# A change to a kernel

A Trainium2 kernel in raw Bass for eight cores. Each change is traced through the code before it is run; then its result is given, and at the end why.

## The inputs

From the reference program:

~~~python
kernel_name = 'mk_adj_ffn_d1_adj_r2_69e2d6'
~~~

The reference program's inputs, by name, type and shape, before any split over the cores:

~~~text
x: float32 [8, 1024, 256]
adj: int32 [8, 1024, 1024]
L0_gnn_attn_w: float32 [3, 512]
L0_gnn_attn_b: float32 [3]
L0_gnn_W1: float32 [3, 256, 1024]
L0_gnn_b1: float32 [3, 1024]
L0_gnn_W2: float32 [3, 1024, 256]
L0_gnn_b2: float32 [3, 256]
L0_gnn_g1: float32 [3, 256]
L0_gnn_beta1: float32 [3, 256]
L0_gnn_g2: float32 [3, 256]
L0_gnn_beta2: float32 [3, 256]
L0_ffn_ln_g: float32 [256]
L0_ffn_ln_b: float32 [256]
L0_ffn_attn_w: float32 [256, 256]
L0_ffn_attn_b: float32 [256]
L0_ffn_gate_w: float32 [8, 256]
L0_ffn_fc1_w: float32 [8, 1024, 256]
L0_ffn_fc1_b: float32 [8, 1024]
L0_ffn_fc2_w: float32 [8, 256, 1024]
L0_ffn_fc2_b: float32 [8, 256]
L0_ffn_next_w: float32 [256, 256]
L0_ffn_next_b: float32 [256]
~~~

## The kernel

This version passes the check below. Parts that the changes do not touch are left out, as marked.

~~~python
from contextlib import ExitStack
import concourse.bass as bass
from concourse import mybir
P = 128
F32 = mybir.dt.float32
BF16 = mybir.dt.bfloat16
F16 = mybir.dt.float16
I32 = mybir.dt.int32
ALU = mybir.AluOpType
ACT = mybir.ActivationFunctionType
CORES = 8
EPS = 1e-5
SLOPE = 0.2
NOT_NBR = 2.0 ** 100
LEAST = -(2.0 ** 120)
W_SCALE, IN_SCALE = 2.0 ** 8, 2.0 ** 4
def adj_ffn_kernel(nc, x, adj, attn_rows, attn_b, w1, w2, bias1, b2_rows, rows, norm_cols, ffn_cols, out_cols,
                   attn_w, next_w, eye, out):
    N, D = x.shape
    NT = N // P
    L = attn_rows.shape[0]
    KD = D // P
    STAGES = w1.shape[0]
    HID = w1.shape[2]
    KH = HID // P
    UR = 4
    U = UR * P
    HALVES = NT // UR
    GNN = L * HALVES
    W_SLOTS = 3
    HID_BANKS = 4
    W_CHUNK, W_BUFS = 1024, 4
    W1_CHUNKS = KD * HID // W_CHUNK
    CHUNKS = 2 * W1_CHUNKS
    assert HALVES == 2 and STAGES == L + HALVES and N == NT * P
    with ExitStack() as ctx:
        def sb(name, shape, dt=F32):
            return ctx.enter_context(nc.sbuf_tensor(name, shape, dt))
        def sem(name):
            return ctx.enter_context(nc.semaphore(name))
        X = sb("X", [P, NT, D + 1])
# ... lines 42 to 50 left out
        row_s = sb("row_s", [P, L, 4, D])
# ... lines 52 to 75 left out
        G = sb("G", [P, NT])
        H = sb("H", [P, NT])
# ... lines 78 to 83 left out
        NORMS = 4
# ... lines 85 to 110 left out
        agg = [ctx.enter_context(nc.psum_tensor(f"agg{i}", [P, 512], F32)) for i in range(UR)]
        ff = [ctx.enter_context(nc.psum_tensor(f"ff{i}", [P, 512], F32)) for i in range(2)]
        work = [ctx.enter_context(nc.psum_tensor(f"work{i}", [P, 512], F32)) for i in range(2)]
# ... lines 114 to 119 left out
        def hid_bank(u, k):
            if u < GNN:
                return ((work[0], work[1], agg[2], agg[3]), (work[0], agg[0], agg[1], work[1]))[u % HALVES][k % HID_BANKS]
            return ((work[0], work[1], agg[2], agg[3]), (work[0], work[1], agg[0], agg[1]))[u - GNN][k % HID_BANKS]
        def nbr_bank(it):
            return (agg[0], agg[1], agg[3], agg[0])[it] if it < UR else work[0]
        x_loaded = [sem(f"x_loaded{i}") for i in range(HALVES)]
        adj_loaded = [sem(f"adj_loaded{i}") for i in range(NT)]
# ... lines 128 to 147 left out
        var_ready = [sem(f"var_ready{i}") for i in range(NORMS + 1)]
        rstd_ready = [sem(f"rstd_ready{i}") for i in range(NORMS + 1)]
        shift_ready = [sem(f"shift_ready{i}") for i in range(NORMS + 1)]
        START = NORMS
        xn_ready = [sem(f"xn_ready{i}") for i in range(HALVES)]
        s_ready = sem("s_ready")
        s_done = sem("s_done")
        s_again = sem("s_again")
        k_dots_done = sem("k_dots_done")
        rows_scaled = sem("rows_scaled")
        dots_done = sem("dots_done")
        cols_ready = sem("cols_ready")
        guard_ready = sem("guard_ready")
        near_guard = sem("near_guard")
        near_h_bcast = sem("near_h_bcast")
        near_bcast = sem("near_bcast")
        near_h_copied = sem("near_h_copied")
        near_agg_done = sem("near_agg_done")
        drop_ready = sem("drop_ready")
        factor_ready = sem("factor_ready")
        near_moved = sem("near_moved")
        h_bcast = sem("h_bcast")
        bcast_done = sem("bcast_done")
        h_copied = sem("h_copied")
        t_ready = sem("t_ready")
        masked = sem("masked")
        dve_masked = sem("dve_masked")
        probs_ready = sem("probs_ready")
        agg_done = sem("agg_done")
        agg_moved = sem("agg_moved")
        h_ready = sem("h_ready")
        turn_done = sem("turn_done")
        hT_scaled = sem("hT_scaled")
        hT_high = sem("hT_high")
        hT_low = sem("hT_low")
        eb_ready = sem("eb_ready")
        w_high = sem("w_high")
        w_split = sem("w_split")
        hid_done = sem("hid_done")
        gelu_done = sem("gelu_done")
        hid_high = sem("hid_high")
        hid_low = sem("hid_low")
        sums_done = sem("sums_done")
        ff_moved = sem("ff_moved")
        z_ready = sem("z_ready")
        x_ready = sem("x_ready")
        betas_doubled = sem("betas_doubled")
        residual_ready = sem("residual_ready")
        n1_ready = sem("n1_ready")
        front_ready = sem("front_ready")
        front_done = sem("front_done")
        front_moved = sem("front_moved")
        attn_done = sem("attn_done")
        xa_split = sem("xa_split")
        yT_ready = sem("yT_ready")
        next_done = sem("next_done")
        o_gelu = sem("o_gelu")
        out_ready = sem("out_ready")
        table_loaded = sem("table_loaded")
        dve_step = sem("dve_step")
        pool_step = sem("pool_step")
        assert L == 3
        block = ctx.enter_context(nc.Block())
        def splits(l):
            return ((0, CHUNKS + W1_CHUNKS), (CHUNKS + W1_CHUNKS, 3 * CHUNKS), (3 * CHUNKS, 4 * CHUNKS),
                    (4 * CHUNKS, STAGES * CHUNKS))[l]
        DVE_MASKS = [((0,) if l == 0 else (), (3, 6) if l == 0 else (3,))[half] for l in range(L) for half in range(HALVES)]
        def masks_before(u, t, by_dve):
            by = lambda v, n: sum((i in DVE_MASKS[v]) == by_dve for i in range(n))
            return sum(by(v, NT) for v in range(u)) + by(u, t + 1)
        OUT_COLS = (((0, U),), ((0, U // 2), (U // 2, U)))
        y_bank = (ff, work)
        next_bank = ((agg[2], agg[3]), (agg[0], agg[1]))
        def half_rows(tensor, half):
            return tensor[half * U:(half + 1) * U, :].rearrange("(p q) d -> p q d", q=UR)
        def tile_cols(row, t):
            half, q = divmod(t, UR)
            return row[:, half * U:(half + 1) * U].rearrange("p (x q) -> p q x", q=UR)[:, q]
        @block.sync
        def _(sp):
            def load_chunk(c):
                s, i = divmod(c, CHUNKS)
                if c >= W_BUFS:
                    sp.wait_ge(w_split, c - W_BUFS + 1)
                if i < W1_CHUNKS:
                    k = W_CHUNK // HID
                    src = w1[s].rearrange("(k p) n -> p k n", p=P)[:, i * k:(i + 1) * k]
                else:
                    k = W_CHUNK // D
                    src = w2[s].rearrange("(k p) n -> p k n", p=P)[:, (i - W1_CHUNKS) * k:(i - W1_CHUNKS + 1) * k]
                sp.dma_start(chunk[:, c % W_BUFS].rearrange("p (k n) -> p k n", k=k), src).then_inc(chunk_in[c % W_BUFS], 16)
            sp.dma_start(x_raw[:, 0:UR], half_rows(x, 0)).then_inc(x_loaded[0], 16)
            sp.dma_start(x_raw[:, UR:NT], half_rows(x, 1)).then_inc(x_loaded[1], 16)
            for t in range(NT):
                half, q = divmod(t, UR)
                sp.dma_start(adj_in[:, (t + UR) % NT], half_rows(adj, half)[:, q]).then_inc(adj_loaded[t], 16)
            for dst, src in ((b2_rows_in, b2_rows.partition_broadcast(P)), (row_s[:], rows.partition_broadcast(P))):
                sp.dma_start(dst, src).then_inc(rows_in, 16)
            sp.dma_start(attn_row[:, 1:L], attn_rows[1:L].partition_broadcast(P)).then_inc(later_rows_in, 16)
# ... lines 247 to 252 left out
            for c in range(CHUNKS, (STAGES - 1) * CHUNKS):
                load_chunk(c)
            sp.wait_ge(guard_ready, GNN)
            for half in range(HALVES):
                sp.dma_start(x_in[:, half * UR:(half + 1) * UR], half_rows(x, half)).then_inc(xin_loaded, 16)
            for c in range((STAGES - 1) * CHUNKS, STAGES * CHUNKS):
                load_chunk(c)
            for f in range(HALVES):
                for i, (a, b) in enumerate(OUT_COLS[f]):
                    for n in range(KD):
                        sp.wait_ge(out_ready, (f + i) * KD + n + 1)
# ... lines 264 to 266 left out
        def _(pool):
            steps = [0]
            def step(ins):
                steps[0] += 1
                ins.then_inc(pool_step, 1)
                pool.wait_ge(pool_step, steps[0])
            def power(kind, a, b, count):
                which = kind % NORMS
                pool.wait_ge(var_ready[kind], count)
                step(pool.tensor_tensor(var_e[:, which, a:b], mv[:, which, a:b, 1], eps_row[:, a:b], ALU.add))
                pool.tensor_tensor(rstd[:, which, a:b], var_e[:, which, a:b], neg_half[:, a:b], ALU.pow)\
                    .then_inc(rstd_ready[kind], 1)
            def second_power(u, r):
                t = u % HALVES * UR + r
                power(1, t, t + 1, u * UR + r + 1)
                pool.wait_ge(rstd_ready[1], u * UR + r + 1)
                pool.tensor_scalar(shift[:, 1, t:t + 1], mv[:, 1, t, 0:1], rstd[:, 1, t:t + 1], -1.0, ALU.mult, ALU.mult)\
                    .then_inc(shift_ready[1], 1)
            def front_power(kind, r):
                power(kind, r, r + 1, r + 1)
            def own_edge(it):
                pool.wait_ge(nbr_made, it + 1)
                own = tile_cols(nbr[:, it], it)
                pool.tensor_tensor(own, own, off_diag[:], ALU.mult).then_inc(nbr_ready, 1)
            def mask(u, t):
                l, half = divmod(u, HALVES)
                if t in DVE_MASKS[u]:
                    return
                if l == 0:
                    pool.wait_ge(nbrt_ready, (half + 1) * UR)
                pool.wait_ge(t_ready, u * NT + t + 1)
                pool.tensor_tensor(prob[:, 1 - half, t], prob[:, 1 - half, t], nbr_t[:, t, half * U:(half + 1) * U], ALU.subtract)\
                    .then_inc(masked, 1)
            def add_b2(u, r):
                l, half = divmod(u, HALVES)
                t = half * UR + r
                pool.wait_ge(turn_done, (u + 1) * KD)
                step(pool.tensor_tensor(h[:, t], h[:, t], row_s[:, l, 0], ALU.mult))
                pool.tensor_tensor(h[:, t], h[:, t], row_s[:, l, 1], ALU.add).then_inc(eb_ready, 1)
            def affine(u, r):
                l, half = divmod(u, HALVES)
                t = half * UR + r
                pool.wait_ge(z_ready, u * UR + r + 1)
                ins = pool.tensor_tensor(X[:, t, 0:D], h[:, t], row_s[:, l, 2], ALU.mult)
                if l < L - 1:
                    ins.then_inc(x_ready, 1)
                else:
                    step(ins)
                    pool.tensor_tensor(X[:, t, 0:D], X[:, t, 0:D], x_in[:, t], ALU.add).then_inc(x_ready, 1)
            def weight_rows():
                pool.wait_ge(rows_in, 2 * 16)
                for i in range(L):
                    step(pool.tensor_tensor(row_s[:, i, 1], row_s[:, i, 1], b2_rows_in[:, i], ALU.add))
            def scaled_rows():
                pool.wait_ge(later_rows_in, 16)
                pool.wait_ge(k_dots_done, 1)
                for i in range(1, L):
                    pool.tensor_tensor(attn_row[:, i], attn_row[:, i], row_s[:, i - 1, 2].unsqueeze(1).to_broadcast([P, 2, D]), ALU.mult)\
                        .then_inc(rows_scaled, 1)
            def residual(u, r):
                l, half = divmod(u, HALVES)
                t = half * UR + r
                pool.wait_ge(x_ready, u * UR + r + 1)
                if u == r == 0:
                    pool.wait_ge(betas_doubled, 1)
                pool.tensor_tensor(h[:, t], X[:, t, 0:D], row_s[:, l, 3], ALU.add).then_inc(residual_ready, 1)
            pool.memset(neg_half[:], -0.5).then_inc(norm_consts, 1)
            pool.memset(eps_row[:], EPS).then_inc(norm_consts, 1)
# ... lines 335 to 337 left out
            pool.tensor_copy(ident16[:], ident[:]).then_inc(ident_ready, 1)
            step(pool.tensor_scalar(off_diag[:], ident[:], -1.0, 1.0, ALU.mult, ALU.add))
            power(START, UR, NT, 2)
            for it in range(NT - 1):
                own_edge(it)
            for l in range(L):
                A, B = HALVES * l, HALVES * l + 1
                for t in range(UR if l else 0, NT):
                    mask(A, t)
                    if l and t == UR:
# ... lines 348 to 354 left out
                    residual(A - 1, 1)
                for r in range(UR):
                    power(0, r, r + 1, A * UR + r + 1)
                if l:
                    residual(A - 1, 2)
                    residual(A - 1, 3)
                for r in range(UR):
                    power(0, UR + r, UR + r + 1, B * UR + r + 1)
                    if l == 0 and r == 1:
                        weight_rows()
                    if l == L - 1 and r % 2:
                        pool.wait_ge(xin_loaded, HALVES * 16)
                        for t in range(UR + 2) if r == 1 else range(UR + 2, NT):
                            step(pool.tensor_tensor(x_in[:, t], x_in[:, t], row_s[:, l, 3], ALU.add))
                if l == 0:
                    scaled_rows()
                    pool.tensor_tensor(row_s[:, 0:L - 1, 3], row_s[:, 0:L - 1, 3], row_s[:, 0:L - 1, 3], ALU.add)\
                        .then_inc(betas_doubled, 1)
                for r in range(UR):
                    add_b2(A, r)
                if l < L - 1:
                    for r in range(UR):
                        second_power(A, r)
                        add_b2(B, r)
                    for r in range(UR):
                        affine(A, r)
                        residual(A, r)
                    for do, r in ((second_power, 0), (mask, 0), (mask, 1), (second_power, 1), (affine, 0), (second_power, 2), (affine, 1),
                                  (second_power, 3), (mask, 2), (affine, 2), (mask, 3)):
                        do(B + 1 if do is mask else B, r)
                else:
                    second_power(A, 0)
                    for r in range(1, UR):
                        second_power(A, r)
                        affine(A, r - 1)
                    affine(A, UR - 1)
                    front_power(2, 0)
                    add_b2(B, 0)
                    front_power(2, 1)
                    front_power(3, 0)
                    add_b2(B, 1)
                    front_power(2, 2)
                    front_power(3, 1)
                    add_b2(B, 2)
                    front_power(2, 3)
                    front_power(3, 2)
                    add_b2(B, 3)
                    front_power(3, 3)
            for kind, r in ((1, 0), (1, 1), (0, 0), (1, 2), (0, 1), (2, 0), (1, 3), (0, 2), (2, 1), (3, 0), (0, 3), (3, 1),
                            (2, 2), (2, 3), (3, 2), (3, 3)):
                if kind == 0:
                    affine(GNN - 1, r)
                elif kind == 1:
                    second_power(GNN - 1, r)
                else:
                    power(kind, UR + r, UR + r + 1, UR + r + 1)
        @block.vector
        def _(dve):
            steps = [0]
            junk_steps = [0, 0]
            junks = [0]
            def step(ins):
                steps[0] += 1
                ins.then_inc(dve_step, 1)
                return steps[0]
            def need(n):
                dve.wait_ge(dve_step, n)
            def reduce(in0, in1, op0, op1, start, accum):
                junks[0] += 1
                slot = junks[0] % 2
                if junk_steps[slot]:
                    need(junk_steps[slot])
                n = in0.shape[-1]
                junk_steps[slot] = step(dve.tensor_tensor_reduce(junk[:, slot, 0:n], in0, in1, 1.0, start, op0, op1, accum))
                return junk_steps[slot]
            def ask_rstd(kind, t, src, done=True):
                which = kind % NORMS
                need(step(dve.bn_stats(stats[:, which, t], src)))
                ins = dve.bn_aggr(mv[:, which, t], stats[:, which, t])
                if done:
                    ins.then_inc(var_ready[kind], 1)
            def make_shift(kind, a, b):
                which = kind % NORMS
                dve.scalar_tensor_tensor(shift[:, which, a:b], mv[:, which, a:b, 0], -1.0, rstd[:, which, a:b], ALU.mult, ALU.mult)\
                    .then_inc(shift_ready[kind], 1)
            def columns(l, half):
                a, b = half * UR, (half + 1) * UR
                dve.wait_ge(s_ready, l * NT + b)
                step(dve.scalar_tensor_tensor(s8[:, a:b], s_ij[:, a:b, 1], 1.0 - SLOPE, zero_row[:, a:b], ALU.mult, ALU.add))
                step(dve.scalar_tensor_tensor(s2[:, a:b], s_ij[:, a:b, 1], SLOPE, zero_row[:, a:b], ALU.mult, ALU.add))
                dve.scalar_tensor_tensor(c8[:, a:b], s_ij[:, a:b, 0], attn_bias[:, l:l + 1], rise_row[:, a:b], ALU.add, ALU.mult)\
                    .then_inc(cols_ready, 1)
            def row_max(l, half, it):
# ... lines 448 to 452 left out
                dve.wait_ge(s_done, l * HALVES + half + 1)
                s_row = (h_bank if again else s_bank[half])[:, 0:U]
                if half:
                    need(first_max[it])
                n = reduce(s_row, nbr[:, it, half * U:(half + 1) * U], ALU.subtract, ALU.max,
                           u_half[:, 0, it:it + 1] if half else LEAST, u_half[:, half, it:it + 1])
                if not half:
                    first_max[it] = n
            first_max = [0] * NT
            LATE_ROWS = (range(UR, NT), range(UR + 2, NT), range(UR + 2, NT))
            def make_guard(a, b, um, g, h, done):
                c = c8[:, a:b]
                need(steps[0])
                step(dve.scalar_tensor_tensor(g_part[:, a:b], um, -SLOPE, c, ALU.mult, ALU.add))
                need(step(dve.scalar_tensor_tensor(h_part[:, a:b], um, -1.0, c, ALU.mult, ALU.subtract)))
                step(dve.scalar_tensor_tensor(g, um, -1.0, g_part[:, a:b], ALU.mult, ALU.min))
                dve.scalar_tensor_tensor(h, um, -SLOPE, h_part[:, a:b], ALU.mult, ALU.min).then_inc(done, 1)
            def guard(u):
                a, b = u % HALVES * UR, (u % HALVES + 1) * UR
                dve.wait_ge(cols_ready, u + 1)
                make_guard(a, b, u_half[:, 1, a:b], G[:, a:b], H[:, a:b], guard_ready)
                if u >= HALVES and u % HALVES == 0:
                    need(steps[0])
                    dve.tensor_tensor(G_drop[:], G[:, a:b], near_G[:], ALU.subtract).then_inc(drop_ready, 1)
            def guard_near(l):
                dve.wait_ge(cols_ready, l * HALVES + 1)
                make_guard(0, UR, u_half[:, 0, 0:UR], near_G[:], near_H[:], near_guard)
            def scores(u, t):
                l, half = divmod(u, HALVES)
                bank = g_bank[half]
                if l and half == 0 and t < UR:
                    bank = near_g_bank
                    if t == 0:
                        dve.wait_ge(near_bcast, l)
                        dve.wait_ge(near_h_copied, l)
                        dve.wait_ge(cols_ready, l * HALVES + 1)
                elif t == (UR if l and half == 0 else 0):
                    dve.wait_ge(bcast_done, u + 1)
                    dve.wait_ge(h_copied, u + 1)
                    dve.wait_ge(cols_ready, (l + 1) * HALVES if u else 1)
                if u == 0 and t == UR:
                    dve.wait_ge(cols_ready, HALVES)
                dve.scalar_tensor_tensor(prob[:, 1 - half, t], bank[:, 0:U], s8[:, t:t + 1], H_row[:, half], ALU.add, ALU.max)\
                    .then_inc(t_ready, 1)
                if t in DVE_MASKS[u]:
                    if u < HALVES:
                        dve.wait_ge(nbrt_ready, (half + 1) * UR)
                    dve.wait_ge(t_ready, u * NT + t + 1)
                    dve.tensor_tensor(prob[:, 1 - half, t], prob[:, 1 - half, t], nbr_t[:, t, half * U:(half + 1) * U], ALU.subtract)\
                        .then_inc(dve_masked, 1)
            def first_sums(u, rows):
                l, half = divmod(u, HALVES)
                near = l and half == 0
                done = {}
                for r in rows:
                    dve.wait_ge(agg_done, u * UR + r + 1)
                    if near:
                        dve.wait_ge(near_moved, (l - 1) * UR + r + 1)
                        dve.wait_ge(factor_ready, l)
                        done[r] = step(dve.scalar_tensor_tensor(near_sum[:, r], near_sum[:, r], factor[:, r:r + 1],
                                                                sum_bank[half][r][:, 0:D + 1], ALU.mult, ALU.add))
                sums = [near_sum[:, r] if near else sum_bank[half][r] for r in range(UR)]
                tile = [half * UR + r for r in range(UR)]
                for r in rows:
                    if near:
                        need(done[r])
                    done[r] = step(dve.reciprocal(rden[:, tile[r]:tile[r] + 1], sums[r][:, D:D + 1]))
                for r in rows:
                    need(done[r])
                    if l:
                        dve.wait_ge(residual_ready, (l - 1) * NT + tile[r] + 1)
                    dve.scalar_tensor_tensor(h[:, tile[r]], sums[r][:, 0:D], rden[:, tile[r]:tile[r] + 1],
                                             h[:, tile[r]] if l else X[:, tile[r], 0:D],
                                             ALU.mult, ALU.add).then_inc(agg_moved, 1)
                for r in rows:
                    dve.wait_ge(agg_moved, u * UR + r + 1)
                    done[r] = step(dve.bn_stats(stats[:, 0, tile[r]], h[:, tile[r]]))
                for r in rows:
                    need(done[r])
                    dve.bn_aggr(mv[:, 0, tile[r]], stats[:, 0, tile[r]]).then_inc(var_ready[0], 1)
            def first_shift(u, r):
                dve.wait_ge(rstd_ready[0], u * UR + r + 1)
                t = u % HALVES * UR + r
                make_shift(0, t, t + 1)
            def turned_low(u, d):
                l, half = divmod(u, HALVES)
                dve.wait_ge(hT_high, u * KD + d + 1)
                dve.tensor_tensor(inT[:, half, 1, d], turn_bank[half][d][:, 0:U], inT[:, half, 0, d], ALU.subtract).then_inc(hT_low, 1)
            def hidden_low(u, k):
                dve.wait_ge(hid_high, u * KH + k + 1)
                dve.tensor_tensor(hid[:, k, 1], hid_bank(u, k)[:, 0:U], hid[:, k, 0], ALU.subtract).then_inc(hid_low, 1)
            def split_low(c):
                s, i = divmod(c, CHUNKS)
                w, i = divmod(i, W1_CHUNKS)
                a, b = i * W_CHUNK, (i + 1) * W_CHUNK
                high, low = [(w1s, w2s)[w][:, s % W_SLOTS, j].rearrange("p k n -> p (k n)")[:, a:b] for j in range(2)]
                dve.wait_ge(w_high, c + 1)
                dve.scalar_tensor_tensor(low, chunk[:, c % W_BUFS], W_SCALE, high, ALU.mult, ALU.subtract).then_inc(w_split, 1)
            def second_sum(u, r):
                l, half = divmod(u, HALVES)
                t = half * UR + r
                n = u * UR + r + 1
                dve.wait_ge(sums_done, n)
                dve.wait_ge(eb_ready, n)
                dve.scalar_tensor_tensor(h[:, t], ff[r % 2][:, 0:D], 1.0 / W_SCALE, h[:, t], ALU.mult, ALU.add)\
                    .then_inc(ff_moved, 1)
            def second_stats(u, r):
                l, half = divmod(u, HALVES)
                t = half * UR + r
                dve.wait_ge(ff_moved, u * UR + r + 1)
                n = step(dve.bn_stats(stats[:, 1, t], h[:, t]))
                if l + 1 < L:
                    reduce(h[:, t], attn_row[:, l + 1, 1], ALU.mult, ALU.add, 0.0, s_raw[:, t, 1:2])
                need(n)
                dve.bn_aggr(mv[:, 1, t], stats[:, 1, t]).then_inc(var_ready[1], 1)
                if l + 1 < L:
                    reduce(h[:, t], attn_row[:, l + 1, 0], ALU.mult, ALU.add, 0.0, s_raw[:, t, 0:1])
                    need(steps[0])
                    dve.scalar_tensor_tensor(s_mid[:, t], neg_sum[:, l + 1], mv[:, 1, t, 0:1], s_raw[:, t], ALU.mult, ALU.add)\
                        .then_inc(dots_done, 1)
            def near_scores(l):
                n = (HALVES * l + 1) * UR
                dve.wait_ge(dots_done, n)
                dve.wait_ge(rstd_ready[1], n)
                dve.tensor_tensor(s_ij[:, 0:UR], s_mid[:, 0:UR], rstd[:, 1, 0:UR].unsqueeze(2).to_broadcast([P, UR, 2]), ALU.mult)\
                    .then_inc(s_ready, UR)
            def front_stats(f, r):
                dve.wait_ge(x_ready, (GNN - HALVES + f) * UR + r + 1)
                ask_rstd(2, f * UR + r, X[:, f * UR + r, 0:D])
            def front_first(f, r):
                t = f * UR + r
                dve.wait_ge(rstd_ready[2], t + 1)
                dve.tensor_scalar(h[:, t], X[:, t, 0:D], mv[:, 2, t, 0:1], rstd[:, 2, t:t + 1], ALU.subtract, ALU.mult)\
                    .then_inc(n1_ready, 1)
                dve.wait_ge(n1_ready, t + 1)
                ask_rstd(3, t, h[:, t])
            def front_shift(f, r):
                t = f * UR + r
                dve.wait_ge(rstd_ready[3], t + 1)
                make_shift(3, t, t + 1)
            def front_second(f, r):
                t = f * UR + r
                dve.wait_ge(rstd_ready[3], t + 1)
                dve.tensor_scalar(z2[:, t], h[:, t], mv[:, 3, t, 0:1], rstd[:, 3, t:t + 1], ALU.subtract, ALU.mult)\
                    .then_inc(front_ready, 1)
            def attention_out(f):
                for d in range(KD):
                    dve.wait_ge(attn_done, f * KD + d + 1)
                    dve.wait_ge(front_moved, f * 3 * KD + d + 1)
                    n = step(dve.scalar_tensor_tensor(xfT[:, d], work[d][:, 0:U], ffn_col[:, 2, d:d + 1], xfT[:, d],
                                                      ALU.add, ALU.add))
                    need(n)
                    need(step(dve.tensor_scalar(inT[:, f, 0, d], xfT[:, d], IN_SCALE, None, ALU.mult)))
                    dve.scalar_tensor_tensor(inT[:, f, 1, d], xfT[:, d], IN_SCALE, inT[:, f, 0, d], ALU.mult, ALU.subtract)\
                        .then_inc(xa_split, 1)
            def output(f):
                dve.wait_ge(front_moved, (f + 1) * 3 * KD)
                for i, (a, b) in enumerate(OUT_COLS[f]):
                    for n in range(KD):
                        dve.wait_ge(o_gelu, (f + i) * KD + n + 1)
                        dve.tensor_tensor(oT[:, f, n, a:b], oT[:, f, n, a:b], x1T[:, f, n, a:b], ALU.add).then_inc(out_ready, 1)
            def score_rows(part):
                if part == 0:
                    dve.wait_ge(rows_in, 2 * 16)
                    dve.wait_ge(later_rows_in, 16)
                    for i in range(1, L):
                        for w in range(2):
                            reduce(row_s[:, i - 1, 3], attn_row[:, i, w], ALU.mult, ALU.add, 0.0, k_dot[:, i, w:w + 1])
                    need(steps[0])
                    dve.tensor_tensor(attn_bias[:, 1:L], attn_bias[:, 1:L], k_dot[:, 1:L, 0], ALU.add).then_inc(k_dots_done, 1)
                if part == 2:
                    dve.wait_ge(rows_scaled, L - 1)
                    dve.wait_ge(k_dots_done, 1)
                    step(dve.tensor_reduce(neg_sum[:, 1:L], attn_row[:, 1:L], mybir.AxisListType.X, ALU.add))
                if part == 3:
                    need(steps[0])
                    step(dve.tensor_tensor(attn_bias[:, 1:L], attn_bias[:, 1:L], k_dot[:, 1:L, 1], ALU.add))
                    need(step(dve.tensor_scalar(neg_sum[:, 1:L], neg_sum[:, 1:L], -1.0, None, ALU.mult)))
                    need(step(dve.tensor_scalar(attn_bias8[:, 1:L], attn_bias[:, 1:L], 1.0 - SLOPE, None, ALU.mult)))
            def start_dots(w, a, b):
                for t in range(a, b):
                    reduce(x_raw[:, t], attn_row[:, 0, w], ALU.mult, ALU.add, 0.0, s_raw[:, t, w:w + 1])
            def start_shift(half):
                dve.wait_ge(rstd_ready[START], half + 1)
                make_shift(START, half * UR, (half + 1) * UR)
            def start_scores(w, a, b):
                need(steps[0])
                need(step(dve.scalar_tensor_tensor(s_mid[:, a:b, w], mv[:, 0, a:b, 0], neg_sum[:, 0, w:w + 1], s_raw[:, a:b, w],
                                                   ALU.mult, ALU.subtract)))
                dve.wait_ge(rstd_ready[START], HALVES)
                return dve.scalar_tensor_tensor(s_ij[:, a:b, w], s_mid[:, a:b, w], -1.0, rstd[:, 0, a:b], ALU.mult, ALU.mult)
# ... lines 644 to 670 left out
            for l in range(L):
                A, B = HALVES * l, HALVES * l + 1
                chunks = iter(range(*splits(l)))
                if l == 0:
# ... lines 675 to 679 left out
                    start_dots(0, UR, NT)
                    need(step(start_scores(0, UR, NT)))
                    columns(0, 1)
                    scores(A, 0)
# ... lines 684 to 691 left out
                    score_rows(0)
                else:
                    late = LATE_ROWS[l]
                    for it in range(UR):
# ... lines 696 to 710 left out
                if l == 0:
                    dve.wait_ge(consts_in, 6 * 16)
                    dve.tensor_scalar(norm_col[:], norm_col[:], IN_SCALE, None, ALU.mult).then_inc(cols_scaled, 1)
                first_sums(A, (0, 1))
                first_sums(A, (2, 3))
                for r in range(UR):
                    first_shift(A, r)
                first_sums(B, (0, 1))
                if l == 0:
                    split_low(next(chunks))
                    split_low(next(chunks))
                if 0 < l < L - 1:
                    split_low(next(chunks))
                first_shift(B, 0)
                first_shift(B, 1)
                for d in range(KD):
                    turned_low(A, d)
                first_sums(B, (2, 3))
                if l == 0:
                    split_low(next(chunks))
                for k in range(KH):
                    hidden_low(A, k)
                    if k < 2:
                        first_shift(B, 2 + k)
                    if l and 2 <= k < (5, 6)[l - 1]:
                        split_low(next(chunks))
                    elif l == 0 and k == 2:
                        split_low(next(chunks))
                    elif l == 0 and k in (4, 6):
                        score_rows(k // 2)
                turned_low(B, 0)
                for r in range(UR):
                    second_sum(A, r)
                    second_stats(A, r)
                    if r == 1:
                        turned_low(B, 1)
                    if l < 2 and r == 1:
                        split_low(next(chunks))
                if l + 1 < L:
                    near_scores(l)
                    columns(l + 1, 0)
                for k in range(KH):
                    hidden_low(B, k)
                    if l + 1 == L:
                        for do, r in (((front_stats, 0),), ((front_stats, 1),), ((front_first, 0), (front_stats, 2)), ((front_first, 1),),
                                      ((front_stats, 3),), ((front_first, 2),), ((front_first, 3),), ())[k]:
                            do(0, r)
                        if k == KH - 1:
                            for r in range(UR - 1):
                                front_shift(0, r)
                        continue
                    if k == 1:
                        split_low(next(chunks))
                    for it in ((), (), (), (0,), (1, 2), (3,), (UR,), (UR + 1,))[k]:
                        row_max(l + 1, 0, it)
                        if it == UR - 1:
                            guard_near(l + 1)
                if l + 1 == L:
                    front_shift(0, UR - 1)
                if l + 1 < L:
                    scores(HALVES * (l + 1), 0)
                for r in range(UR):
                    second_sum(B, r)
                    second_stats(B, r)
                    if l + 1 < L and r in (0, UR - 1):
                        scores(HALVES * (l + 1), 1 if r == 0 else 2)
                    elif l + 1 == L and r == 3:
                        front_stats(1, 0)
                    if l + 1 == L and r == 2:
                        attention_out(0)
                if l + 1 < L:
                    scores(HALVES * (l + 1), UR - 1)
            front_first(1, 0)
            front_stats(1, 1)
            for k, steps_between in enumerate((((front_first, 1),), ((front_stats, 2),), ((front_second, 0), (front_stats, 3)),
                                               ((front_first, 2), (front_second, 1)), ((front_first, 3),), ((front_second, 2),),
                                               ((front_second, 3),), ())):
                hidden_low(GNN, k)
                for do, r in steps_between:
                    do(1, r)
            chunks = iter(range(*splits(L)))
            for c in range(W1_CHUNKS):
                split_low(next(chunks))
            attention_out(1)
            for c in chunks:
                split_low(c)
            for k in range(KH):
                hidden_low(GNN + 1, k)
                if k == 1:
                    output(0)
            output(1)
        @block.scalar
        def _(act):
            tables = [0]
            def table(function):
                if tables[0]:
                    act.wait_ge(table_loaded, tables[0])
                act.activation(act_tick[:], tick_in[:], function).then_inc(table_loaded, 1)
                tables[0] += 1
            def normalise(kind, count, dst, src, t, done):
                which = kind % NORMS
                act.wait_ge(shift_ready[kind], count)
                act.activation(dst, src, ACT.Identity, scale=rstd[:, which, t:t + 1], bias=shift[:, which, t:t + 1])\
                    .then_inc(done, 1)
            def start_norm(t):
                normalise(START, t // UR + 1, X[:, t, 0:D], x_raw[:, t], t, xn_ready[t // UR])
            def neighbours(it):
                act.wait_ge(adj_loaded[it], 16)
                act.activation(nbr[:, it], adj_in[:, (it + UR) % NT], ACT.Relu, scale=-NOT_NBR, bias=far_col[:, 0:1]).then_inc(nbr_made, 1)
            def neighbours_turned(it):
                act.wait_ge(nbrt_done, it + 1)
                src = nbr_bank(it)[:, :].bitcast(BF16).rearrange("p (t n) -> p t n", n=P)
                act.activation(nbr_t[:, :, it * P:(it + 1) * P], src, ACT.Copy).then_inc(nbrt_ready, 1)
            def copy_h(u):
                act.wait_ge(h_bcast, u + 1)
                if u >= HALVES and u % HALVES == 0:
                    act.wait_ge(t_ready, u * NT + UR)
                act.activation(H_row[:, u % HALVES], h_bank[:, 0:U], ACT.Copy).then_inc(h_copied, 1)
            def far_scores(l, r):
                t, n = UR + r, (HALVES * l + 1) * UR + r + 1
                act.wait_ge(dots_done, n)
                act.wait_ge(rstd_ready[1], n)
                act.activation(s_ij[:, t], s_mid[:, t], ACT.Copy, scale=rstd[:, 1, t:t + 1]).then_inc(s_ready, 1)
            def far_columns(l):
                act.wait_ge(s_ready, (l + 1) * NT)
                act.activation(s8[:, UR:NT], s_ij[:, UR:NT, 1], ACT.Copy, scale=1.0 - SLOPE)
                act.activation(s2[:, UR:NT], s_ij[:, UR:NT, 1], ACT.Copy, scale=SLOPE)
                act.activation(c8[:, UR:NT], s_ij[:, UR:NT, 0], ACT.Identity, scale=1.0 - SLOPE, bias=attn_bias8[:, l:l + 1])\
                    .then_inc(cols_ready, 1)
            def copy_near_h(l):
                act.wait_ge(near_h_bcast, l)
                act.activation(H_row[:, 0], near_h_bank[:, 0:U], ACT.Copy).then_inc(near_h_copied, 1)
            def make_factor(l):
                act.wait_ge(drop_ready, l)
                act.activation(factor[:], G_drop[:], ACT.Exp).then_inc(factor_ready, 1)
            def move_near(l, r):
                act.wait_ge(near_agg_done, (l - 1) * UR + r + 1)
                act.activation(near_sum[:, r], agg[r][:, 0:D + 1], ACT.Copy).then_inc(near_moved, 1)
            def exps(u, t):
                by_dve = t in DVE_MASKS[u]
                act.wait_ge(dve_masked if by_dve else masked, masks_before(u, t, by_dve))
                act.activation(prob[:, 1 - u % HALVES, t], prob[:, 1 - u % HALVES, t], ACT.Exp, bias=s2[:, t:t + 1])\
                    .then_inc(probs_ready, 1)
            def first_norm(u, r):
                t = u % HALVES * UR + r
                normalise(0, u * UR + r + 1, h[:, t], h[:, t], t, h_ready)
            def second_norm(u, r):
                t = u % HALVES * UR + r
                if u < GNN - HALVES:
                    act.wait_ge(dots_done, u * UR + r + 1)
                normalise(1, u * UR + r + 1, h[:, t], h[:, t], t, z_ready)
            def turned(u):
                l, half = divmod(u, HALVES)
                for d in range(KD):
                    bank = turn_bank[half][d][:, 0:U]
                    act.wait_ge(turn_done, u * KD + d + 1)
                    act.activation(bank, bank, ACT.Identity, scale=norm_col[:, l, 0, d:d + 1], bias=norm_col[:, l, 1, d:d + 1])\
                        .then_inc(hT_scaled, 1)
                    act.wait_ge(hT_scaled, u * KD + d + 1)
                    act.activation(inT[:, half, 0, d], bank, ACT.Copy).then_inc(hT_high, 1)
            def gelu(u, k):
                n = u * KH + k
                stage = u // HALVES if u < GNN else L + u - GNN
                bank = hid_bank(u, k)[:, 0:U]
                act.wait_ge(hid_done, n + 1)
                act.activation(bank, bank, ACT.Gelu, bias=bias1s[:, stage, k:k + 1],
                               scale=1.0 / (W_SCALE * IN_SCALE)).then_inc(gelu_done, 1)
            def hidden_high(u, k):
                n = u * KH + k
                act.wait_ge(gelu_done, n + 1)
                act.activation(hid[:, k, 0], hid_bank(u, k)[:, 0:U], ACT.Copy).then_inc(hid_high, 1)
            def hidden(u, k):
                if k == KH - 1:
                    hidden_high(u, k - 1)
                gelu(u, k)
                if 0 < k < KH - 1:
                    hidden_high(u, k - 1)
                if k == KH - 1:
                    hidden_high(u, k)
            def split_high(c):
                s, i = divmod(c, CHUNKS)
                w, i = divmod(i, W1_CHUNKS)
                high = (w1s, w2s)[w][:, s % W_SLOTS, 0].rearrange("p k n -> p (k n)")[:, i * W_CHUNK:(i + 1) * W_CHUNK]
                act.wait_ge(chunk_in[c % W_BUFS], (c // W_BUFS + 1) * 16)
                act.activation(high, chunk[:, c % W_BUFS], ACT.Copy, scale=W_SCALE).then_inc(w_high, 1)
            def front_second(f, r):
                t = f * UR + r
                normalise(3, t + 1, z2[:, t], h[:, t], t, front_ready)
            def front_moves(f, a, b):
                for i in range(a, b):
                    which, d = divmod(i, KD)
                    act.wait_ge(front_done, f * 3 * KD + i + 1)
                    if which == 0:
                        act.activation(xfT[:, d], agg[d][:, 0:U], ACT.Copy).then_inc(front_moved, 1)
                    elif which == 1:
                        act.activation(nT[:, d], agg[2 + d][:, 0:U], ACT.Identity, scale=ffn_col[:, 0, d:d + 1],
                                       bias=ffn_col[:, 1, d:d + 1]).then_inc(front_moved, 1)
                    else:
                        act.activation(x1T[:, f, d], agg[d][:, 0:U], ACT.Copy).then_inc(front_moved, 1)
            def expert_out(f, d, i=0):
                a, b = OUT_COLS[f][i]
                act.wait_ge(sums_done, GNN * UR + (f + i) * KD + d + 1)
                act.activation(yT[:, d, a:b], y_bank[i][d][:, 0:b - a], ACT.Identity, scale=1.0 / W_SCALE, bias=out_col[:, f, d:d + 1])\
                    .then_inc(yT_ready, 1)
            def last_gelu(f, i=0):
                a, b = OUT_COLS[f][i]
                for n in range(KD):
                    act.wait_ge(next_done, (f + i) * KD + n + 1)
                    act.activation(oT[:, f, n, a:b], next_bank[i][n][:, 0:b - a], ACT.Gelu, bias=out_col[:, HALVES, n:n + 1])\
                        .then_inc(o_gelu, 1)
# ... lines 921 to 937 left out
            for l in range(L):
                A, B = HALVES * l, HALVES * l + 1
# ... lines 940 to 1039 left out
        def _(pe):
            def turn_neighbours(it):
                pe.wait_ge(nbr_ready, it + 1)
                if it == UR - 1 or it > UR:
                    pe.wait_ge(nbrt_ready, it if it > UR else 1)
                bank = nbr_bank(it)[:, :].bitcast(BF16)
                for t in range(NT):
                    ins = pe.transpose(bank[:, t * P:(t + 1) * P], tile_cols(nbr[:, it], t), ident16[:])
                ins.then_inc(nbrt_done, 1)
            def fill(count):
                for i in range(count):
                    pe.matmul(g_bank[0][:, 0:U], ident16[:], nbr[:, i % 2, 0:U], start=True, stop=True)
            def s_rows(l, half, a=0, b=UR):
                for r in range(a, b):
                    t = half * UR + r
                    pe.wait_ge(s_ready, l * NT + t + 1)
                    ins = pe.transpose(tile_cols(s_bank[half][:, 0:U], r), s_ij[:, t, 1:2].to_broadcast([P, P]), ident[:])
                if b == UR:
                    ins.then_inc(s_done, 1)
            def s_rows_again(l):
                pe.wait_ge(h_copied, HALVES * l + 1)
                for r in range(UR):
                    ins = pe.transpose(tile_cols(h_bank[:, 0:U], r), s_ij[:, r, 1:2].to_broadcast([P, P]), ident[:])
                ins.then_inc(s_again, 1)
# ... lines 1064 to 1077 left out
            def broadcast_near(l):
                pe.wait_ge(near_guard, l)
                pe.wait_ge(hT_low, l * HALVES * KD)
                pe.wait_ge(hid_low, (l * HALVES - 1) * KH + KH - 2)
                for bank, col, done in ((near_h_bank, near_H, near_h_bcast), (near_g_bank, near_G, near_bcast)):
                    for r in range(UR):
                        ins = pe.transpose(bank[:, r * P:(r + 1) * P], col[:, r:r + 1].to_broadcast([P, P]), ident[:])
                    ins.then_inc(done, 1)
# ... lines 1086 to 1108 left out
            def turn(u):
                half = u % HALVES
                pe.wait_ge(agg_moved, (u + 1) * UR)
                for d in range(KD):
                    for r in range(UR):
                        t = half * UR + r
                        if d == 0:
                            pe.wait_ge(h_ready, u * UR + r + 1)
                        ins = pe.transpose(turn_bank[half][d][:, r * P:(r + 1) * P], h[:, t, d * P:(d + 1) * P], ident[:])
                    ins.then_inc(turn_done, 1)
            PARTS = ((0, 0), (1, 0), (0, 1))
            def hidden(u, k):
# ... lines 1121 to 1123 left out
                if k == 0:
                    pe.wait_ge(w_split, stage * CHUNKS + W1_CHUNKS)
                    if u >= GNN:
                        pe.wait_ge(xa_split, (u - GNN + 1) * KD)
                if k >= HID_BANKS:
                    pe.wait_ge(hid_low, n - HID_BANKS + 1)
                if u == GNN + 1 and k == 2:
                    pe.wait_ge(front_moved, HALVES * 3 * KD)
                for i, j in PARTS:
                    for d in range(KD):
                        if k == 0 and u < GNN:
                            pe.wait_ge(hT_low if j else hT_high, u * KD + d + 1)
                        ins = pe.matmul(hid_bank(u, k)[:, 0:U], w1s[:, slot, i, d, k * P:(k + 1) * P], inT[:, half, j, d],
                                        start=(d == 0 and i + j == 0), stop=(d == KD - 1 and j == 1))
                ins.then_inc(hid_done, 1)
            FIRST_TWO = ((0, 0, KH - 2), (1, 0, KH - 4), (0, KH - 2, KH), (1, KH - 4, KH))
# ... lines 1140 to 1157 left out
            def front_turn(f, a, b):
                pe.wait_ge(front_ready, (f + 1) * UR)
                for i in range(a, b):
                    which, d = divmod(i, KD)
                    if which == 2:
                        pe.wait_ge(front_moved, f * 3 * KD + d + 1)
                    for r in range(UR):
                        t = f * UR + r
                        src = (h[:, t], z2[:, t], X[:, t, 0:D])[which]
                        dst = agg[d + 2 * (which == 1)][:, 0:U].rearrange("p (x q) -> p q x", q=UR)[:, r]
                        ins = pe.transpose(dst, src[:, d * P:(d + 1) * P], ident[:])
                    ins.then_inc(front_done, 1)
            def attention(f):
                pe.wait_ge(hid_low, (GNN + f) * KH)
                for d in range(KD):
                    for c in range(KD):
                        pe.wait_ge(front_moved, f * 3 * KD + KD + c + 1)
                        ins = pe.matmul(work[d][:, 0:U], attn_ws[:, c, d * P:(d + 1) * P], nT[:, c], start=(c == 0), stop=(c == KD - 1))
                    ins.then_inc(attn_done, 1)
            def expert_sums(f, d, i=0, first=0, last=KH):
                u, slot = GNN + f, (L + f) % W_SLOTS
                a, b = OUT_COLS[f][i]
                if first == 0:
                    if d == 0:
                        pe.wait_ge(w_split, (L + f + 1) * CHUNKS)
                    if f == 0:
                        pe.wait_ge(ff_moved, GNN * UR)
                    elif i == 0:
                        pe.wait_ge(yT_ready, d + 1)
                    else:
                        pe.wait_ge(hid_low, (GNN + HALVES) * KH)
                for k in range(first, last):
                    if i == 0:
# ... lines 1191 to 1196 left out
            def last_product(f, i=0):
                a, b = OUT_COLS[f][i]
                for c in range(KD):
                    pe.wait_ge(yT_ready, (f + i) * KD + c + 1)
                    for n in range(KD):
                        if f and c == 0 and i == 0:
                            pe.wait_ge(o_gelu, n + 1)
                        ins = pe.matmul(next_bank[i][n][:, 0:b - a], next_ws[:, c, n * P:(n + 1) * P], yT[:, c, a:b],
                                        start=(c == 0), stop=(c == KD - 1))
                        if c == KD - 1:
                            ins.then_inc(next_done, 1)
# ... lines 1208 to 1218 left out
            for l in range(L):
                A, B = HALVES * l, HALVES * l + 1
# ... lines 1221 to 1288 left out
def kernel(**inputs):
# ... lines 1290 to 1293 left out
    B, N, D = a["x"].shape
    E = a["L0_ffn_fc1_w"].shape[0]
    L = a["L0_gnn_W1"].shape[0]
    HALVES = 2
    def columns(v):
        return np.swapaxes(v.reshape(*v.shape[:-1], v.shape[-1] // P, P), -1, -2)
# ... lines 1300 to 1326 left out
    args = [nc.dram_tensor(f"in_{k}", maps[0][k].shape, mybir.dt.from_np(maps[0][k].dtype), kind="ExternalInput").ap() for k in order]
    out = nc.dram_tensor("out", (D // P, P, N), F32, kind="ExternalOutput").ap()
# ... lines 1329 to 1332 left out
~~~

## The check

Each version is built for the chip and then run in the instruction-level simulator with its race detector on. The run must end, and the outputs must be finite and agree with the reference within bounds. A version can fail by a data race, a semaphore race, a deadlock, NaN or inf, wrong values, a read of memory that it has not written, or a refusal by the build. The simulator fills memory that was never written with NaN and refuses most reads of bytes that still belong to an earlier tile. The race detector takes semaphore waits and drains, with what follows from them, as order. Queue order serves between TensorE's matmuls and transposes, except in the row-tile case below; on another engine it does not order a compute instruction's write after an earlier compute instruction's read, whatever the distance. It also counts as data races, when nothing orders them, two engines on one PSUM bank and 32-partition quadrant, reads included; two matmuls from different row tiles of one tiling mode into one bank and quadrant; and two Pool instructions in which different Q7 cores both read or both write the same 16 partitions, the cores being counted from each operand's start partition. A wait on an engine's compute instruction covers its earlier compute instructions. Most reads of SBUF or PSUM bytes last written under another tensor's name are refused, padding included.

## Change 1, to the kernel above

~~~diff
--- before.py
+++ after.py
@@ -388,18 +388,8 @@
                         second_power(A, r)
                         affine(A, r - 1)
                     affine(A, UR - 1)
-                    front_power(2, 0)
-                    add_b2(B, 0)
-                    front_power(2, 1)
-                    front_power(3, 0)
-                    add_b2(B, 1)
-                    front_power(2, 2)
-                    front_power(3, 1)
-                    add_b2(B, 2)
-                    front_power(2, 3)
-                    front_power(3, 2)
-                    add_b2(B, 3)
-                    front_power(3, 3)
+                    for kind, r in ((2, 0), (2, 1), (3, 0), (2, 2), (3, 1), (2, 3), (3, 2), (3, 3)):
+                        front_power(kind, r)
             for kind, r in ((1, 0), (1, 1), (0, 0), (1, 2), (0, 1), (2, 0), (1, 3), (0, 2), (2, 1), (3, 0), (0, 3), (3, 1),
                             (2, 2), (2, 3), (3, 2), (3, 3)):
                 if kind == 0:
@@ -570,6 +560,12 @@
                     need(steps[0])
                     dve.scalar_tensor_tensor(s_mid[:, t], neg_sum[:, l + 1], mv[:, 1, t, 0:1], s_raw[:, t], ALU.mult, ALU.add)\
                         .then_inc(dots_done, 1)
+            def add_b2(u, r):
+                l, half = divmod(u, HALVES)
+                t = half * UR + r
+                dve.wait_ge(turn_done, (u + 1) * KD)
+                need(step(dve.tensor_tensor(h[:, t], h[:, t], row_s[:, l, 0], ALU.mult)))
+                dve.tensor_tensor(h[:, t], h[:, t], row_s[:, l, 1], ALU.add).then_inc(eb_ready, 1)
             def near_scores(l):
                 n = (HALVES * l + 1) * UR
                 dve.wait_ge(dots_done, n)
@@ -744,6 +740,9 @@
                     second_stats(A, r)
                     if r == 1:
                         turned_low(B, 1)
+                    if l + 1 == L and r:
+                        for q in ((), (0,), (1,), (2, 3))[r]:
+                            add_b2(B, q)
                     if l < 2 and r == 1:
                         split_low(next(chunks))
                 if l + 1 < L:
@@ -753,7 +752,7 @@
                     hidden_low(B, k)
                     if l + 1 == L:
                         for do, r in (((front_stats, 0),), ((front_stats, 1),), ((front_first, 0), (front_stats, 2)), ((front_first, 1),),
-                                      ((front_stats, 3),), ((front_first, 2),), ((front_first, 3),), ())[k]:
+                                      ((front_stats, 3),), ((front_first, 2),), (), ((front_first, 3),))[k]:
                             do(0, r)
                         if k == KH - 1:
                             for r in range(UR - 1):
@@ -782,9 +781,9 @@
                     scores(HALVES * (l + 1), UR - 1)
             front_first(1, 0)
             front_stats(1, 1)
-            for k, steps_between in enumerate((((front_first, 1),), ((front_stats, 2),), ((front_second, 0), (front_stats, 3)),
-                                               ((front_first, 2), (front_second, 1)), ((front_first, 3),), ((front_second, 2),),
-                                               ((front_second, 3),), ())):
+            for k, steps_between in enumerate(((), ((front_first, 1),), ((front_stats, 2),),
+                                               ((front_second, 0), (front_stats, 3)), ((front_first, 2),),
+                                               ((front_second, 1), (front_first, 3)), ((front_second, 2),), ((front_second, 3),))):
                 hidden_low(GNN, k)
                 for do, r in steps_between:
                     do(1, r)
~~~

### Trace

1. The hunks in order.
   - Pool, last layer: four `add_b2(B, r)` calls vanish. The eight `front_power` calls stay, in the order (2,0),(2,1),(3,0),(2,2),(3,1),(2,3),(3,2),(3,3).
   - Vector: a new `add_b2`. It waits on `turn_done`, multiplies and adds on `h[:, t]` with `row_s`, and increments `dve_step` and `eb_ready`.
   - Vector A loop, l=2: `add_b2(B, q)`, with q=0 at r=1, q=1 at r=2, and q=2,3 at r=3.
   - Vector B hidden loop: `front_first(0,3)` moves from k=6 to k=7.
   - Vector tail: the front steps of half 1 move later among `hidden_low(GNN, k)`.

2. Pool order first. The old and new `front_power` lists are identical once the adds are removed, so `rstd_ready[2]` and `rstd_ready[3]` keep their counts. The waits that go with the removed block are `turn_done >= 12` (u=5, KD=2, from the two `turn_bank` entries and 256-column inputs) and the `pool_step` waits. They belonged only to the adds. No later Pool line shown needs turn(B).

3. Operands of the new add. `h` and `row_s` are both SBUF tensors over all 128 partitions, both F32, and start in one quadrant. `row_s[:, 2, 1]` was last written by Pool in `weight_rows` at l=0, before `add_b2(0, 0)`. The Vector engine has since waited on `eb_ready` many times, and a wait covers the earlier Pool instructions. `row_s[:, 2, 0]` comes from the load that `weight_rows` waits for. Legal and ordered.

4. Does the new write to `h[:, 4]` overtake a reader? ACT `first_norm(5, 0)` writes z there, and PE `turn(5)` waits for `h_ready` and reads it. `dve.wait_ge(turn_done, 12)` follows both transposes groups. The multiply is awaited by `need(step(...))`, so the add reads finished bytes. The add's completion is awaited in `second_sum(5, 0)` by `eb_ready >= 21`. The data path for the moved tile itself closes, provided `eb_ready` counts what it should.

5. Is turn(B) available that early? At r=1 the code first runs `turned_low(B, 1)`, which waits `hT_high >= 12`. ACT issues that only after `turn_done >= 12`. So the new wait adds no new blocking.

6. Now the `eb_ready` counts. Units 0 to 3 give 16. For A=4 Pool gives 17, 18, 19, 20 by
   `pool.tensor_tensor(h[:, t], h[:, t], row_s[:, l, 1], ALU.add).then_inc(eb_ready, 1)`.
   The reader is `dve.wait_ge(eb_ready, n)` with n = u*UR+r+1, so 17, 18, 19, 20 for A and 21 to 24 for B.
   - Vector r=0: waits 17; no add.
   - Vector r=1: waits 18, then `add_b2(5, 0)` increments. This is meant to be the 21st increment, but Vector has only waited for 18.
   - Vector r=2: waits 19, then another increment.
   - Vector r=3: waits 20, then two more.
   If Pool has done only 18 at r=1, the Vector increment itself makes 19, and `second_sum(4, 2)` passes before Pool's bias add on `h[:, 2]` has finished. Question: does something else order Pool's 19th and 20th before the Vector increment?

7. Candidate: the `turn_done >= 12` wait. `turn(5)` waits `agg_moved >= 24` (Vector) and `h_ready >= 21..24` (ACT). `first_norm(5, r)` waits `shift_ready[0]` from `first_shift(B, r)`, which waits `rstd_ready[0] >= 21..24` from Pool's `power(0, UR + r, ...)`. In Pool's program those four powers, and the x_in adds among them, stand before `for r in range(UR): add_b2(A, r)`. So turn(B) proves Pool reached the powers, not that it finished any add of A.

8. Candidate: `hT_high >= 12` through ACT. `second_norm(4, 0)` on ACT waits `shift_ready[1]`, which Pool raises in `second_power(A, 0)` after all four adds; ACT having passed that would order everything. But `turned(5)` makes both d in one call, and `turned_low(B, 0)` is placed before `second_sum(A, 0)`. Vector raises the A tile's `var_ready[1]` only in `second_stats(A, 0)`, after that. If ACT ran `second_norm(4, 0)` before `turned(5)`, Vector would wait on ACT and ACT on Vector. Hence `turned(5)` precedes it, and `hT_high` carries no news of Pool's adds.

9. Candidate: `sums_done >= 18`. PE's `sums` is left out. What it must feed is `ff[r % 2]`, with weights, hidden tiles and the bank's release by `ff_moved`; none of these comes from Pool's adds. Printed lines show `eb_ready` waited only in `second_sum`. `var_ready` and `dve_step` are Vector's own increments. No order is found.

10. Do other semaphores with two incrementing engines have the same shape? `cols_ready` is raised by Vector and ACT, but its handovers run through `s_ready`, `dots_done` and `near_guard` chains. That does not help `eb_ready`: here the later owner increments while two of the earlier owner's increments are unordered with it. The old code had one incrementing engine for `eb_ready`, strict FIFO on Pool, so every threshold had one meaning.

11. Is it also a data race? With the wait of 19 attributable to either engine, Pool's write of `h[:, 2]` and Vector's read and write in `second_sum(4, 2)` lose their order too. That follows from the ambiguous wait, and is met after it. In ordinary timing Pool probably finished A's adds during A's hidden products, since `turn_done >= 10` came long before; values would then be right.

12. Remaining hunks. Half 0: `front_first(0, 3)` at k=7 comes before `front_shift(0, 0..2)`, and `front_shift(0, 3)` follows the loop with `rstd_ready[3] >= 4`; Pool's last is `front_power(3, 3)`. It closes. Half 1: Pool (3,0) needs `front_first(1, 0)`, before the loop; (3,1) needs k=1; (2,3) needs `front_stats` at k=3; (3,3) needs k=5; `front_second(1, 3)` at k=7 is met. One open matter: if PE placed `front_turn(1, ...)` before `hidden(GNN, 7)`, a cycle would arise. PE's order is left out, and `front_turn`'s second kind writes agg[2] and agg[3], the banks of hidden k=6 and 7, which suggests it comes after.

13. Weighing. The moved data are ordered through `turn_done`, and operands are legal. The `eb_ready` increments from Vector at r=1 and r=2 are unordered with Pool's 19th and 20th, and the waits for 19 and 20 can be met by either. The forecast is a semaphore race on `eb_ready`, found at the last layer's first half, ahead of any derived data race; a PE cycle is only a possibility in unseen lines.

Verdict before the run: it fails with a semaphore race (chance of passing: 6 in 100).

### Result

The version failed with a semaphore race.

~~~text
SemaphoreRace: DVE (I-1883) waits for semaphore $180 eb_ready >= 19, which can be met by Pool (I-617) (incremented it to 19) and also by DVE (I-1880) (incremented it to 21): on hardware the wait may pass after either.
~~~

## Trying a fix

Steps 6 to 9 found this. DVE (I-1883) is the wait of 19 in `second_sum(4, 2)`; Pool (I-617) is the 19th add. DVE (I-1880) is `add_b2(5, 0)`'s increment, meant as 21. It must follow Pool's 20th increment.

~~~diff
--- before.py
+++ after.py
@@ -565,4 +565,6 @@
                 t = half * UR + r
                 dve.wait_ge(turn_done, (u + 1) * KD)
+                if r == 0:
+                    dve.wait_ge(eb_ready, u * UR)
                 need(step(dve.tensor_tensor(h[:, t], h[:, t], row_s[:, l, 0], ALU.mult)))
                 dve.tensor_tensor(h[:, t], h[:, t], row_s[:, l, 1], ALU.add).then_inc(eb_ready, 1)
~~~

The wait for 20 puts every Vector increment after the Pool increments that the waits for 19 and 20 count. It blocks nothing new: the existing wait for 17 already needs Pool past its `x_in` adds, and the other three adds need only `turn_done` of 10. Later Vector increments stay in sequence. The remaining risk is that the first fault hid a cycle or race in the left-out PE or ACT order around the later front steps. Chance of passing: 87 in 100.

The patched version passed the check.

The run confirms the wait for 20 as a cure; the patched version was not run on a chip. All of the change stays. "It blocks nothing new" is false as worded: `add_b2(B, 0)` now waits at r=1 for Pool's 19th and 20th increments, which `second_sum` needed only at r=2 and r=3, so that overlap is given up. "Need only `turn_done`" omits Pool's own `pool_step` waits. No other printed place needs mending.

## Why change 1 failed

The deciding rule comes from the message and from how a wait for at least a count works: an increment that the wait did not count is safe when it is ordered after the wait or after the increments that the wait counted. Vector's first increment was ordered after neither. Before the change, Pool alone raised `eb_ready`, in its own program order, so each threshold had one meaning.

A chip could be harmed (not run). The Trainium skill's overview says engines run in parallel and synchronize only through semaphores. If Pool lagged, `second_sum(A, 2)` could read and write `h[:, 2]` before Pool's bias add finished.

The trace in hindsight. The forecast was right, by the real cause. Step 6 decided it, and steps 7 to 9 tested possible orderings; these hold.

Step 9 rested on the left-out `sums`, and step 8 inferred ACT's order from a would-be cycle; the message confirms that no order covers the wait for 19. Step 12 left PE's place for `front_turn(1, ...)` open. The patched version keeps the moved front steps and runs to its end, so that cycle does not exist in it. Step 11's derived race on `h[:, 2]` is gone there too, because Vector's first increment now follows Pool's 20th, so the waits for 19 and 20 cover Pool's adds. Step 4's proviso on `eb_ready` was the fault itself.

To carry over. When work moves to another engine but keeps incrementing the old counting semaphore, check for each wait on it that every increment of the new engine which the wait does not count is ordered after that wait, or after the increments that the wait counts; otherwise the wait can be ambiguous.
